# A change to a kernel

A Trainium2 kernel in raw Bass. Each change is traced through the code before it is run; then its result is given, and at the end why.

## The inputs

From the reference program:

~~~python
kernel_name = 'mk_decoder_postln_d1_seqx_r8_4ee709'
~~~

The reference program's inputs, by name, type and shape:

~~~text
x: float32 [2, 256, 128]
ctx_1024: float32 [2, 512, 128]
L0_attn_router_w: float32 [1, 128]
L0_attn_router_b: float32 [1]
L0_attn_wq: float32 [256, 128]
L0_attn_wk: float32 [256, 128]
L0_attn_wv: float32 [256, 128]
L0_xattn_Wq: float32 [16, 128, 8]
L0_xattn_bq: float32 [16, 8]
L0_xattn_Wk: float32 [16, 128, 8]
L0_xattn_bk: float32 [16, 8]
L0_xattn_Wv: float32 [16, 128, 8]
L0_xattn_bv: float32 [16, 8]
L0_xattn_Wo: float32 [128, 128]
L0_xattn_bo: float32 [128]
L0_ffn_Wg_s: float32 [256, 128]
L0_ffn_Wu_s: float32 [256, 128]
L0_ffn_Wd_s: float32 [128, 256]
L0_ffn_Wg: float32 [8, 256, 128]
L0_ffn_Wu: float32 [8, 256, 128]
L0_ffn_Wd: float32 [8, 128, 256]
L0_ffn_Wr: float32 [8, 128]
L0_ffn_rb: float32 [8]
~~~

## The kernel

This version passes the check below. Parts that the changes do not touch are left out, as marked.

~~~python
import numpy as np
import concourse.bass as bass
from concourse import mybir
from contextlib import ExitStack
F32 = mybir.dt.float32
F32R = mybir.dt.float32r
ALU = mybir.AluOpType
ACT = mybir.ActivationFunctionType
AX = mybir.AxisListType
P = 128
B, T, S, D = 2, 256, 512, 128
H, DH = 16, 8
INNER, EXPERTS = 256, 8
FFNS = EXPERTS + 1
TT, SC, IC = T // P, S // P, INNER // P
KEEP = T // 2
EPS = 1e-5
SCALE = 1.0 / float(np.sqrt(DH))
TINY = 1.2e-38
SETS = 4
I_OF = (0, 2, 1, 3)
BAND = 32
MAX_HI, MAX_LO = 24, 25
STEPS_ATT = B * H
UNITS = B * H
E_LAG = 7
PV_LAG = 8
E_BANKS = 3
FIRST_EXPERT = UNITS + PV_LAG
EARLY_UP = (FIRST_EXPERT - 2, FIRST_EXPERT - 1)
# ... lines 31 to 38 stand in the diff
    slots = []
    for n in range(FIRST_EXPERT):
# ... lines 41 to 43 left out
        slots += [("max", g) for g in range(B * SETS) if max_step(g) == n]
        slots += [(kind, 0) for kind, at in zip(CHAIN, CHAIN_AT[0]) if at == n]
# ... lines 46 to 52 stand in the diff
    ctx = ExitStack()
    with ctx:
        def sb(name, shape, dt=F32):
            return ctx.enter_context(nc.sbuf_tensor(name, shape, dt))
        def sem(name):
            return ctx.enter_context(nc.semaphore(name))
        x_sb = sb("x_sb", [P, B * TT, D])
        flip_sb = sb("flip_sb", [P, B * TT, D])
        row_sb = sb("row_sb", [P, D + 1])
        rw_w, rw_b = row_sb[:, 0:D], row_sb[:, D:D + 1]
        ctx_sb = sb("ctx_sb", [P, B * S])
        wqb_sb, wkb_sb = sb("wqb_sb", [P, P + 1]), sb("wkb_sb", [P, P + 1])
        wq_sb, bq_sb, wk_sb, bk_sb = wqb_sb[:, 0:P], wqb_sb[:, P:P + 1], wkb_sb[:, 0:P], wkb_sb[:, P:P + 1]
        wv_sb = sb("wv_sb", [P, H * DH])
# ... lines 67 to 74 left out
        wg_hi, wg_lo, wu_hi, wu_lo = (sb(n, [P, FFNS, INNER], F32R) for n in ("wg_hi", "wg_lo", "wu_hi", "wu_lo"))
        ident = sb("ident", [P, P])
# ... lines 77 to 84 stand in the diff
        rw_wide = sb("rw_wide", [P, B * TT, P])
        rw, rank, kept = (sb(n, [P, B * TT]) for n in ("rw", "rank", "kept"))
# ... lines 87 to 92 stand in the diff
        x1 = sb("x1", [P, B * TT, D])
        x1_bo = sb("x1_bo", [P, B * TT, D])
        x1t = sb("x1t", [P, B, T])
        k_hi, k_lo = sb("k_hi", [P, B, S], F32R), sb("k_lo", [P, B, S], F32R)
        q_hi, q_lo = sb("q_hi", [P, B, T], F32R), sb("q_lo", [P, B, T], F32R)
        k_band = sb("k_band", [P, B, SETS, S], F32R)
        q_band = sb("q_band", [P, B, SETS, T], F32R)
        q_max = sb("q_max", [P, 2, T], F32R)
        v_aug = sb("v_aug", [P, B, SC, H, 32])
# ... lines 102 to 108 left out
        x2 = sb("x2", [P, B * TT, D])
        x2t = sb("x2t", [P, B, T])
        x2t_hi, x2t_lo = sb("x2t_hi", [P, B, T], F32R), sb("x2t_lo", [P, B, T], F32R)
# ... lines 112 to 119 left out
        weight = sb("weight", [P, B, TT, EXPERTS])
# ... lines 121 to 123 left out
        hidden = ctx_sb[:, :].rearrange("p (f c t) -> p f c t", f=2, c=IC)
        out_sb = x1
        ring = [ctx.enter_context(nc.psum_tensor(f"ring{i}", [P, 2, 512], F32)) for i in range(2)]
# ... lines 127 to 136 stand in the diff
                                          "bias", "bv", "wg", "wu", "wd")}
        ident_ready, later_ready, sel_ready, one_rows_ready, ident_r_ready, wide_blank, ones_ready = (
            sem(n) for n in ("ident_ready", "later_ready", "sel_ready", "one_rows_ready", "ident_r_ready", "wide_blank",
# ... lines 140 to 146 stand in the diff
            sem(n) for n in ("q_full", "q_hi_ready", "q_lo_ready", "q_sel_full", "q_band_ready"))
        x1T_full, x1t_ready = sem("x1T_full"), sem("x1t_ready")
        shift_ready = sem("shift_ready")
        scores_full, maxima = sem("scores_full"), sem("maxima")
        slot_full, slot_act = sem("slot_full"), sem("slot_act")
# ... lines 152 to 154 left out
        var_ready, rstd_ready = sem("var_ready"), sem("rstd_ready")
        x1_ready, x1_bo_ready = sem("x1_ready"), sem("x1_bo_ready")
        h_ready, ht_ready, attn_ready = sem("h_ready"), sem("ht_ready"), sem("attn_ready")
        x2_ready, x2t_ready, x2t_hi_ready, x2t_split, logits_ready, e_neg_ready = (
            sem(n) for n in ("x2_ready", "x2t_ready", "x2t_hi_ready", "x2t_split", "logits_ready", "e_neg_ready"))
        w_lo = sem("w_lo")
# ... lines 161 to 170 stand in the diff
        @block.sync
# ... lines 172 to 179 stand in the diff
            load("flip1", flip_sb[:, TT:, :], x_flip[:, TT:, :])
            load("wg", wg_sb[:, :, :], w_gate)
# ... lines 182 to 189 left out
        def _(pool):
            steps = [0]
            def link(ins):
                steps[0] += 1
                ins.then_inc(pool_step, 1)
                pool.wait_ge(pool_step, steps[0])
            nc.gpsimd.memset(ident[:, :], 0.0)
            nc.gpsimd.memset(neg_half[:, :], -0.5)
            link(nc.gpsimd.memset(later[:, :, :], -TINY))
            nc.gpsimd.affine_select(out=ident[:, :], in_=ident[:, :], compare_op=ALU.not_equal, fill=1.0, base=0,
# ... lines 200 to 228 stand in the diff
                                    channel_multiplier=0).then_inc(earlier8_ready, 1)
            def residual_2():
                pool.wait_ge(ld["bias"], 16)
                for b in range(B):
                    pool.wait_ge(x1_ready, b + 1)
# ... lines 234 to 260 left out
            power(2, 0).then_inc(rstd_ready, 1)
            for f in range(B * FFNS):
                b, e = divmod(f, FFNS)
                if f == CHAIN_AT[1][2] + 1 - FIRST_EXPERT:
                    power(3, TT).then_inc(rstd_ready, 1)
# ... lines 266 to 271 stand in the diff
                    pool.wait_ge(added, m)
                x2_b = x2[:, TT * b:TT * b + TT, :].rearrange("p t d -> p (t d)")
                nc.gpsimd.tensor_tensor(x2_b, x2_b, scaled[:, m % 2, :], ALU.add).then_inc(added, 1)
        @block.scalar
        def _(act):
            def load(name, dst, src):
                act.dma_start(dst, src).then_inc(ld[name], 16)
# ... lines 279 to 282 left out
            load("bias", bias_sb[:, :], bv_bo_br[:, D:].to_broadcast([P, D + EXPERTS]))
            load("bv", bv_sb[:, :], bv_bo_br[:, 0:D].rearrange("o (p u) -> (o p) u", u=1))
# ... lines 285 to 290 stand in the diff
            def filled(item):
                act.wait_ge(slot_full, SLOT_OF[item] + 1)
                return slot_bank(item)
            def band_of(b, s, src):
# ... lines 295 to 304 stand in the diff
                    nc.scalar.copy(x1t[:, 0, :], x1T_bank[:, 0:T]).then_inc(x1t_ready, 1)
                else:
# ... lines 307 to 313 stand in the diff
                nc.scalar.activation(q_hi[:, b, :], src[:, 0:T], ACT.Identity, bias=bq_sb).then_inc(q_hi_ready, 1)
            def normalize_x1():
                act.wait_ge(shift_ready, 1)
                for t in range(TT):
                    last = nc.scalar.activation(x1[:, TT + t, :], pre_ln[:, TT + t, :], ACT.Identity, bias=shift[:, t:t + 1],
                                                scale=rstd[:, TT + t:TT + t + 1])
                last.then_inc(x1_ready, 1)
            def empty(item):
                kind, i = item
                src = filled(item)
                if kind in ("k0", "k1"):
                    band_of(int(kind == "k1"), i, src[:, :]).then_inc(slot_act, 1)
                elif kind == "q0":
# ... lines 327 to 337 stand in the diff
                    act.wait_ge(slot_full, SLOT_OF[("half", 4 * g - 5, 1)] + 1)
                nc.scalar.copy(q_max[:, g % 2, :], src[:, 0:T]).then_inc(slot_act, 1)
            def exps(u):
# ... lines 341 to 343 left out
                for half in range(2):
                    src = filled(("half", u, half))
                    nc.scalar.activation(probs[:, w % 3, 2 * jp + half, :, :], src[:, :].rearrange("p (c t) -> p c t", c=2),
                                         ACT.Exp, scale=SCALE).then_inc(slot_act, 1)
# ... lines 348 to 354 stand in the diff
                nc.scalar.activation(ht[:, :], e_bank[2][:, 0:T], ACT.Identity, bias=bv_sb[:, :]).then_inc(ht_ready, 1)
            def copy_x2t():
                act.wait_ge(chain_full, 4)
                nc.scalar.copy(x2t[:, 1, :], e_bank[2][:, 0:T]).then_inc(x2t_ready, 1)
                nc.scalar.copy(x2t_hi[:, 1, :], e_bank[2][:, 0:T]).then_inc(x2t_hi_ready, 1)
# ... lines 360 to 367 left out
            def scale_rows(f):
                b, e = divmod(f, FFNS)
                if e == FFNS - 1:
                    return
                act.wait_ge(y_full, f + 1)
                m, y = f - b, down_bank[f % 2]
                if m >= 2:
                    act.wait_ge(added, m - 1)
                if e == 0:
                    nc.scalar.activation(scaled[:, m % 2, :], y[:, 0:TT * D], ACT.Copy, scale=0.5).then_inc(scaled_ready, 1)
                else:
                    if e == 1:
                        act.wait_ge(weights_ready, b + 1)
                    for t in range(TT):
# ... lines 382 to 397 stand in the diff
                if 0 <= n - E_LAG < UNITS:
                    exps(n - E_LAG)
                for item in SIDE.get(n, ()):
                    if item[0] == "x1T":
                        copy_x1t(1)
                    elif item[0] == "q1":
# ... lines 404 to 410 stand in the diff
                        q_max_of(g)
            exp_logits(0)
# ... lines 413 to 415 left out
            for f in range(B * FFNS):
                n = FIRST_EXPERT + f
                if f and f + 1 < B * FFNS:
# ... lines 419 to 431 stand in the diff
            def link(ins):
                steps[0] += 1
                ins.then_inc(dve_step, 1)
                dve.wait_ge(dve_step, steps[0])
            def statistics_of(src, lo):
                for t in range(lo, lo + TT):
                    last = nc.vector.bn_stats(stats[:, t, :], src[:, t, :])
                link(last)
            def variance_of(lo, neg=False):
                for t in range(lo, lo + TT):
                    last = nc.vector.bn_aggr(moments[:, t, :], stats[:, t, :])
                link(last)
                if neg:
                    nc.vector.tensor_scalar(neg_mean[:, :], moments[:, lo:lo + TT, 0], -1.0, None, ALU.mult)
                nc.vector.tensor_scalar(var_eps[:, lo:lo + TT], moments[:, lo:lo + TT, 1], EPS, None,
                                        ALU.add).then_inc(var_ready, 1)
            def normalize(dst, src, lo, k, signal):
                dve.wait_ge(rstd_ready, k + 1)
                for t in range(lo, lo + TT):
                    last = nc.vector.tensor_scalar(dst[:, t, :], src[:, t, :], moments[:, t, 0:1], rstd[:, t:t + 1],
                                                   ALU.subtract, ALU.mult)
                last.then_inc(signal, 1)
            nc.vector.memset(warm[:, :], 0.0).then_inc(ready_to_warm, 1)
# ... lines 455 to 464 stand in the diff
                    dve.wait_ge(ld["row"], 16)
# ... lines 466 to 475 stand in the diff
                    dve.wait_ge(later_ready, 1)
                dve.wait_ge(rw_rows, b + 1)
                for t in range(TT):
                    last = nc.vector.scalar_tensor_tensor(out=junk[:, t, :], in0=rank_bank[b][:, 0:T],
# ... lines 480 to 491 stand in the diff
            def k_lo_of(b):
                dve.wait_ge(k_hi_ready, b + 1)
                nc.vector.scalar_tensor_tensor(out=k_lo[:, b, :], in0=k_bank[b], scalar=bk_sb,
                                               in1=k_hi[:, b, :].bitcast(F32), op0=ALU.add,
                                               op1=ALU.subtract).then_inc(k_lo_ready, 1)
            def q_lo_of(b):
                dve.wait_ge(q_hi_ready, b + 1)
                src = q_bank if b == 0 else slot_bank(("q1", 0))
# ... lines 500 to 517 stand in the diff
                else:
                    dve.wait_ge(chain_full, CHAIN.index(kind) + 1)
                return chain_bank(kind, b)
            def divide(b):
                src = chain_src("oT", b)[:, :].rearrange("p (t q x) -> p t q x", t=TT, x=32)
# ... lines 523 to 531 left out
            def attn_out(b):
# ... lines 533 to 539 left out
                statistics_of(pre_ln, lo)
                variance_of(lo)
# ... lines 542 to 555 stand in the diff
                for t in range(TT):
                    last = nc.vector.tensor_tensor(logits[:, t, :], src[:, EXPERTS * t:EXPERTS * (t + 1)], br_sb[:, :], ALU.add)
# ... lines 558 to 574 left out
            def silu_of(f):
# ... lines 576 to 578 left out
                nc.vector.scalar_tensor_tensor(out=silu2[:, f % 2, :], in0=tanh_sb[:, f % 2, :], scalar=1.0, in1=g_bank[f % 2],
                                               op0=ALU.add, op1=ALU.mult).then_inc(silu_done, 1)
            def hidden_of(f):
                dve.wait_ge(silu_done, f + 1)
                dve.wait_ge(u_full, f + 1)
                if f >= 2:
# ... lines 585 to 621 stand in the diff
            hidden_of(0)
            silu_of(1)
            hidden_of(1)
            for f in range(B * FFNS):
# ... lines 626 to 630 left out
                    divide(1)
# ... lines 632 to 640 stand in the diff
                    route(1)
                if f == FFNS - 1:
# ... lines 643 to 674 stand in the diff
                pe.wait_ge(rw_ready, b + 1)
                for t in range(TT):
                    last = nc.tensor.transpose(rank_bank[b][:, P * t:P * t + P], rw_wide[:, TT * b + t, :], ident[:, :])
                last.then_inc(rw_rows, 1)
# ... lines 679 to 683 left out
            def q_proj_into(dst, b):
# ... lines 685 to 687 left out
                else:
                    pe.wait_ge(slot_act, taken_by_act(("x1T", 1)))
                return nc.tensor.matmul(dst[:, 0:T], wq_sb, x1t[:, b, :], start=True, stop=True)
            pe.wait_ge(ones_ready, 1)
            keep_busy(e_bank[2], 16)
# ... lines 693 to 729 stand in the diff
                                            start=True, stop=True, tile_position=(band.start, 0))
                last.then_inc(scores_full, 1)
# ... lines 732 to 742 stand in the diff
                        pe.wait_ge(slot_act, taken_by_act(SLOTS[i - E_BANKS]))
# ... lines 744 to 830 left out
            def up(f):
                b, e = divmod(f, FFNS)
# ... lines 833 to 847 stand in the diff
                e = f % FFNS
                pe.wait_ge(hidden_ready, f + 1)
# ... lines 850 to 856 stand in the diff
                        pe.wait_ge(scaled_ready, f - 2 - (f - 2) // FFNS + 1)
                for t in range(TT):
# ... lines 859 to 864 stand in the diff
                dst = take_slot(item)
                if kind in ("k0", "k1"):
# ... lines 867 to 869 left out
                elif kind == "q1s":
                    for s in (2 * i, 2 * i + 1):
                        last = q_select_into(dst[:, T * (s % 2):T * (s % 2) + T], 1, s)
                elif kind == "x1T":
# ... lines 874 to 885 stand in the diff
                if n < STEPS_ATT:
# ... lines 887 to 892 stand in the diff
                    if n == max_step(g):
# ... lines 894 to 946 left out
~~~

## The check

Each version is built for the chip and then run in the instruction-level simulator with its race detector on. The run must end, and the outputs must be finite and agree with the reference within bounds. A version can fail by a data race, a semaphore race, a deadlock, NaN or inf, wrong values, a read of memory that it has not written, or a refusal by the build. The simulator fills memory that was never written with NaN and refuses most reads of bytes that still belong to an earlier tile.

## Change 1, to the kernel above

~~~diff
--- before.py
+++ after.py
@@ -31,8 +31,8 @@
 STEPS = FIRST_EXPERT + B * FFNS
 def max_step(g):
     return 6 if g == 0 else 4 * g + 5
-SIDE = {0: (("k0", 3), ("q0", 2)), 1: (("k1", 0), ("q0", 3)), 2: (("v", 0), ("k1", 1)), 3: (("k1", 2),), 4: (("x1T", 1), ("v", 1)),
-        5: (("q1", 0), ("k1", 3)), E_LAG: (("q1s", 0), ("q1s", 1))}
+SIDE = {0: (("k0", 1),), 1: (("k0", 2), ("q0", 1)), 2: (("k1", 0), ("q0", 2)), 3: (("k0", 3), ("q0", 3)), 4: (("k1", 1),),
+        5: (("x1T", 1), ("k1", 2)), 6: (("q1", 0), ("k1", 3)), 8: (("q1s", 0),), 9: (("q1s", 1),)}
 CHAIN = ("oT", "hT", "attn", "x2T", "router")
 CHAIN_AT = ((32, 33, 34, 36, 37), tuple(FIRST_EXPERT + f for f in (1, 2, 3, 5, 6)))
 def e_ring():
@@ -46,7 +46,7 @@
     return slots
 SLOTS = e_ring()
 SLOT_OF = {item: i for i, item in enumerate(SLOTS)}
-BY_ACT = ("half", "max", "k0", "q0", "k1", "v", "x1T", "q1s")
+BY_ACT = ("half", "max", "k0", "q0", "k1", "x1T", "q1s")
 def taken_by_act(item):
     return sum(before[0] in BY_ACT for before in SLOTS[:SLOT_OF[item] + 1])
 def decoder_layer(nc, x_rows, x_flip, row_router, ctx_t, wq_bq, wk_bk, wv, wo_wr, bv_bo_br, w_gate, w_up, w_down, out):
@@ -77,8 +77,11 @@
         ident_r = sb("ident_r", [P, P], F32R)
         later = sb("later", [P, TT, T])
         earlier8 = sb("earlier8", [P, TT, EXPERTS, EXPERTS])
-        all_one = sb("all_one", [P, P])
-        sel_k_hi, sel_k_lo, sel_q_hi, sel_q_lo = (sb(n, [P, H, 4, DH], F32R) for n in ("sel_k_hi", "sel_k_lo", "sel_q_hi", "sel_q_lo"))
+        all_one = sb("all_one", [P, T])
+        sel = sb("sel", [P, H, 9, DH], F32R)
+        SEL_Q_HI, SEL_Q_LO, SEL_K_HI, SEL_K_LO = 0, 2, 4, 5
+        wq_band, bq_band = sb("wq_band", [P, 4, 4, DH]), sb("bq_band", [P, 4, 4, DH])
+        neg_lo = sb("neg_lo", [P, 1])
         one_rows = sb("one_rows", [P, 1])
         neg_half = sb("neg_half", [P, TT])
         warm = sb("warm", [P, 1])
@@ -87,6 +90,12 @@
         junk = sb("junk", [P, TT, T])
         stats = sb("stats", [P, B * TT, 6])
         moments = sb("moments", [P, B * TT, 2])
+        x_sum = sb("x_sum", [P, TT, D])
+        stats_2 = sb("stats_2", [P, 2 * TT, 6])
+        moments_2 = sb("moments_2", [P, 2, TT, 2])
+        var_eps_2 = sb("var_eps_2", [P, 2, TT])
+        apart = sb("apart", [P, TT, 2])
+        picked = sb("picked", [P, TT, 2])
         var_eps, rstd = sb("var_eps", [P, B * TT]), sb("rstd", [P, B * TT])
         neg_mean, shift = sb("neg_mean", [P, TT]), sb("shift", [P, TT])
         pre_ln = sb("pre_ln", [P, B * TT, D])
@@ -127,10 +136,9 @@
         e_bank = [ctx.enter_context(nc.psum_tensor(f"e_bank{i}", [P, 512], F32)) for i in range(E_BANKS)]
         o_bank = ctx.enter_context(nc.psum_tensor("o_bank", [P, 512], F32))
         k_bank = (ring[1][:, 0, :], ring[1][:, 1, :])
-        k_sel_bank = (ring[0][:, 0, :], ring[0][:, 1, :], o_bank[:, :])
-        q0_sel_bank = (e_bank[0], e_bank[2])
-        rank_bank = (e_bank[0], e_bank[1])
-        x1T_bank, q_bank = e_bank[2], e_bank[0]
+        v_bank = (ring[0][:, 0, :], ring[0][:, 1, :])
+        rank_bank = (e_bank[0], o_bank)
+        x1T_bank, q_first, q_bank = e_bank[2], e_bank[0][:, 0:T], e_bank[1][:, 0:T]
         g_bank, u_bank = (ring[0][:, 0, :], ring[1][:, 0, :]), (ring[0][:, 1, :], ring[1][:, 1, :])
         down_bank = (e_bank[0], e_bank[1])
         ld = {n: sem("ld_" + n) for n in ("row", "x0", "x1", "flip0", "flip1", "ctx0", "ctx1", "wk", "wv", "wq", "wo",
@@ -140,7 +148,10 @@
                              "ones_ready"))
         earlier8_ready = sem("earlier8_ready")
         v_zero, v_blank = sem("v_zero"), sem("v_blank")
-        rw_ready, rw_rows, ready_to_warm, rank_done = (sem(n) for n in ("rw_ready", "rw_rows", "ready_to_warm", "rank_done"))
+        rw_dots, rw_ready, rw_rows, ready_to_warm, rank_done = (
+            sem(n) for n in ("rw_dots", "rw_ready", "rw_rows", "ready_to_warm", "rank_done"))
+        rstd_2_ready, band_zero, q_first_ready = sem("rstd_2_ready"), sem("band_zero"), sem("q_first_ready")
+        v_full, v_ready = sem("v_full"), sem("v_ready")
         k_full, k_hi_ready, k_lo_ready, k_sel_full, k_band_ready = (
             sem(n) for n in ("k_full", "k_hi_ready", "k_lo_ready", "k_sel_full", "k_band_ready"))
         q_full, q_hi_ready, q_lo_ready, q_sel_full, q_band_ready = (
@@ -161,10 +172,11 @@
         g_full, u_full, y_full = sem("g_full"), sem("u_full"), sem("y_full")
         tanh_done, silu_done, hidden_ready, y_free = (sem(n) for n in ("tanh_done", "silu_done", "hidden_ready", "y_free"))
         scaled_ready, added, weights_ready = sem("scaled_ready"), sem("added"), sem("weights_ready")
+        first_rows_full = sem("first_rows_full")
         out_ready, stored = sem("out_ready"), sem("stored")
         dve_step, pool_step = sem("dve_step"), sem("pool_step")
         def slot_bank(item):
-            return e_bank[SLOT_OF[item] % E_BANKS]
+            return e_bank[(SLOT_OF[item] + 2) % E_BANKS]
         def chain_bank(kind, b):
             return slot_bank((kind, 0)) if b == 0 else e_bank[2]
         block = ctx.enter_context(nc.Block())
@@ -172,8 +184,8 @@
         def _(sp):
             def load(name, dst, src):
                 sp.dma_start(dst, src).then_inc(ld[name], 16)
+            load("row", row_sb[:, :], row_router.to_broadcast([P, D + 1]))
             load("x0", x_sb[:, 0:TT, :], x_rows[:, 0:TT, :])
-            load("row", row_sb[:, :], row_router.to_broadcast([P, D + 1]))
             load("flip0", flip_sb[:, 0:TT, :], x_flip[:, 0:TT, :])
             load("wq", wqb_sb[:, :], wq_bq)
             load("x1", x_sb[:, TT:, :], x_rows[:, TT:, :])
@@ -200,29 +212,23 @@
                                     pattern=[[-1, P]], channel_multiplier=1).then_inc(ident_ready, 1)
             nc.gpsimd.affine_select(out=later[:, :, :], in_=later[:, :, :], compare_op=ALU.is_gt, fill=0.0,
                                     base=0, pattern=[[P, TT], [-1, T]], channel_multiplier=1).then_inc(later_ready, 1)
-            for tile in (sel_k_hi, sel_k_lo, sel_q_hi, sel_q_lo):
-                last = nc.gpsimd.memset(tile[:, :, :, :].bitcast(F32), 0.0)
-            link(last)
+            link(nc.gpsimd.memset(sel[:, :, :, :].bitcast(F32), 0.0))
             pool.wait_ge(ident_ready, 1)
-            ident_hk = ident[:, :].rearrange("p (k h) -> p h k", h=H)
-            for tile, slot in ((sel_k_hi, 0), (sel_k_hi, 2), (sel_k_lo, 1), (sel_q_hi, 0), (sel_q_hi, 1), (sel_q_lo, 2)):
-                nc.gpsimd.tensor_copy(tile[:, :, slot, :], ident_hk).then_inc(sel_ready, 1)
+            own = ident[:, :].rearrange("p (k h) -> p h k", h=H).unsqueeze(2).to_broadcast([P, H, 2, DH])
+            nc.gpsimd.tensor_copy(sel[:, :, 4:7:2, :], own).then_inc(sel_ready, 1)
+            nc.gpsimd.tensor_copy(sel[:, :, 0:2, :], own).then_inc(sel_ready, 1)
             def power(k, lo, n=TT):
                 pool.wait_ge(var_ready, k + 1)
                 return nc.gpsimd.tensor_tensor(rstd[:, lo:lo + n], var_eps[:, lo:lo + n], neg_half[:, 0:n], ALU.pow)
-            def v_ones(b):
-                for a in range(2):
-                    nc.gpsimd.memset(v_aug[:, b, :, 8 * a:8 * a + 8, 16 + DH * a:16 + DH * (a + 1)], 1.0).then_inc(v_blank, 1)
+            pool.wait_ge(var_ready, 1)
+            nc.gpsimd.tensor_tensor(var_eps_2[:, :, :], var_eps_2[:, :, :], neg_half[:, :].unsqueeze(1).to_broadcast([P, 2, TT]),
+                                    ALU.pow).then_inc(rstd_2_ready, 1)
+            pool.wait_ge(x1_ready, 1)
             nc.gpsimd.tensor_copy(ident_r[:, :], ident[:, :]).then_inc(ident_r_ready, 1)
             nc.gpsimd.memset(max_wide[:, :, :, :, :].bitcast(F32), 0.0).then_inc(wide_blank, 1)
-            pool.wait_ge(v_zero, 1)
-            v_ones(0)
-            power(0, 0).then_inc(rstd_ready, 1)
             power(1, TT).then_inc(rstd_ready, 1)
-            pool.wait_ge(rstd_ready, 2)
+            pool.wait_ge(rstd_ready, 1)
             nc.gpsimd.tensor_tensor(shift[:, :], neg_mean[:, :], rstd[:, TT:2 * TT], ALU.mult).then_inc(shift_ready, 1)
-            pool.wait_ge(v_zero, 2)
-            v_ones(1)
             link(nc.gpsimd.memset(earlier8[:, :, :, :], 1.0))
             nc.gpsimd.affine_select(out=earlier8[:, :, :, :], in_=earlier8[:, :, :, :], compare_op=ALU.is_gt, fill=0.0,
                                     base=0, pattern=[[0, TT], [1, EXPERTS], [-1, EXPERTS]],
@@ -266,6 +272,8 @@
                 if e == FFNS - 1:
                     power(4 + b, TT * b).then_inc(rstd_ready, 1)
                     continue
+                if f == B * FFNS - 2:
+                    continue
                 m = f - b
                 pool.wait_ge(scaled_ready, m + 1)
                 if m:
@@ -285,6 +293,19 @@
             load("wo", wor_sb[:, :], wo_wr)
             act.wait_ge(ready_to_warm, 1)
             nc.scalar.activation(warm[:, :], warm[:, :], ACT.Exp)
+            def v_ones(b):
+                act.wait_ge(v_zero, b + 1)
+                for a in range(2):
+                    nc.scalar.copy(v_aug[:, b, :, 8 * a:8 * a + 8, 16 + DH * a:16 + DH * (a + 1)],
+                                   all_one[:, 0:H // 2 * DH].rearrange("p (h k) -> p h k", k=DH).unsqueeze(1).to_broadcast(
+                                       [P, SC, H // 2, DH]))
+            def first_band_weights():
+                act.wait_ge(ld["wq"], 16)
+                act.wait_ge(band_zero, 2)
+                nc.scalar.copy(wq_band[:, :, 0:3, :], wq_sb.rearrange("p (k h) -> p h k", h=H)[:, 0:4, :].unsqueeze(2).to_broadcast(
+                    [P, 4, 3, DH])).then_inc(q_first_ready, 1)
+                nc.scalar.activation(bq_band[:, :, 0:3, :], ident[:, :].rearrange("p (k h) -> p h k", h=H)[:, 0:4, :].unsqueeze(
+                    2).to_broadcast([P, 4, 3, DH]), ACT.Copy, scale=bq_sb).then_inc(q_first_ready, 1)
             def k_hi_of(b):
                 act.wait_ge(k_full, b + 1)
                 nc.scalar.activation(k_hi[:, b, :], k_bank[b], ACT.Identity, bias=bk_sb).then_inc(k_hi_ready, 1)
@@ -295,10 +316,20 @@
                 return nc.scalar.activation(k_band[:, b, s, :], src, ACT.Identity, bias=one_rows[:, :])
             def k_band_of(s):
                 act.wait_ge(k_sel_full, s + 1)
-                band_of(0, s, k_sel_bank[s]).then_inc(k_band_ready, 1)
-            def q_band_of(s):
-                act.wait_ge(q_sel_full, s + 1)
-                nc.scalar.copy(q_band[:, 0, s, :], q0_sel_bank[s][:, 0:T]).then_inc(q_band_ready, 1)
+                band_of(0, s, o_bank[:, :]).then_inc(k_band_ready, 1)
+            def v_of(b):
+                act.wait_ge(v_full, b + 1)
+                v = v_bank[b].rearrange("p (c a h k) -> p c a h k", c=SC, a=2, k=DH)
+                nc.scalar.copy(v_aug[:, b, :, 0:8, 0:DH], v[:, :, 0, :, :])
+                nc.scalar.copy(v_aug[:, b, :, 8:16, DH:2 * DH], v[:, :, 1, :, :]).then_inc(v_ready, 1)
+            def q_first_hi():
+                act.wait_ge(q_full, 1)
+                nc.scalar.copy(q_band[:, 0, 0, :], q_first).then_inc(q_first_ready, 1)
+            def spread_weights():
+                act.wait_ge(rw_dots, 1)
+                for t in range(TT, 2 * TT):
+                    last = nc.scalar.activation(rw_wide[:, t, :], all_one[:, 0:P], ACT.Copy, scale=rw[:, t:t + 1])
+                last.then_inc(rw_ready, 1)
             def copy_x1t(b):
                 if b == 0:
                     act.wait_ge(x1T_full, 1)
@@ -307,7 +338,7 @@
                     nc.scalar.copy(x1t[:, 1, :], filled(("x1T", 1))[:, 0:T]).then_inc(slot_act, 1)
             def q_hi_of(b):
                 if b == 0:
-                    act.wait_ge(q_full, 1)
+                    act.wait_ge(q_full, 2)
                     src = q_bank
                 else:
                     src = filled(("q1", 0))
@@ -327,11 +358,6 @@
                     nc.scalar.copy(q_band[:, 0, i, :], src[:, 0:T]).then_inc(slot_act, 1)
                 elif kind == "q1s":
                     nc.scalar.copy(q_band[:, 1, 2 * i:2 * i + 2, :].rearrange("p s t -> p (s t)"), src[:, :]).then_inc(slot_act, 1)
-                elif kind == "v":
-                    act.wait_ge(v_blank, 2 * (i + 1))
-                    v = src[:, :].rearrange("p (c a h k) -> p c a h k", c=SC, a=2, k=DH)
-                    nc.scalar.copy(v_aug[:, i, :, 0:8, 0:DH], v[:, :, 0, :, :])
-                    nc.scalar.copy(v_aug[:, i, :, 8:16, DH:2 * DH], v[:, :, 1, :, :]).then_inc(slot_act, 1)
             def q_max_of(g):
                 src = filled(("max", g))
                 if g >= 2:
@@ -348,7 +374,7 @@
             def copy_o(pair):
                 act.wait_ge(pv_done, 4 * (pair + 1))
                 if pair >= 2:
-                    act.wait_ge(h_ready, 1)
+                    act.wait_ge(slot_full, SLOT_OF[("oT", 0)] + 1)
                 nc.scalar.copy(o_sb[:, pair % 2, :], o_bank[:, 0:T]).then_inc(o_moved, 1)
             def copy_ht():
                 act.wait_ge(chain_full, 2)
@@ -382,16 +408,18 @@
                         last = nc.scalar.activation(scaled[:, m % 2, D * t:D * t + D], y[:, D * t:D * t + D],
                                                     ACT.Copy, scale=weight[:, b, t, e - 1:e])
                     last.then_inc(scaled_ready, 1)
+            first_band_weights()
+            v_ones(0)
+            v_ones(1)
             k_hi_of(0)
             k_hi_of(1)
+            v_of(0)
+            copy_x1t(0)
+            v_of(1)
+            q_first_hi()
             act.wait_ge(one_rows_ready, 1)
             k_band_of(0)
-            copy_x1t(0)
-            k_band_of(1)
             q_hi_of(0)
-            k_band_of(2)
-            q_band_of(0)
-            q_band_of(1)
             for n in range(FIRST_EXPERT):
                 if n in (17, 25, 33):
                     copy_o((n - 17) // 8)
@@ -404,7 +432,9 @@
                         q_hi_of(1)
                     else:
                         empty(item)
-                if n == 3:
+                if n == 0:
+                    spread_weights()
+                if n == 4:
                     normalize_x1()
                 for g in range(B * SETS):
                     if n == max_step(g):
@@ -419,13 +449,12 @@
                     tanh_of(f + 1)
                 if n == CHAIN_AT[1][4] + 2:
                     exp_logits(1)
-                if f:
+                if f and f < B * FFNS - 1:
                     scale_rows(f - 1)
                 if n == CHAIN_AT[1][1] + 1:
                     copy_ht()
                 if n == CHAIN_AT[1][3] + 1:
                     copy_x2t()
-            scale_rows(B * FFNS - 1)
         @block.vector
         def _(dve):
             steps = [0]
@@ -455,10 +484,13 @@
             nc.vector.memset(all_one[:, :], 1.0).then_inc(ones_ready, 1)
             for b in range(B):
                 nc.vector.memset(v_aug[:, b, :, :, :], 0.0).then_inc(v_zero, 1)
+            for tile in (wq_band, bq_band):
+                nc.vector.memset(tile[:, :, :, :], 0.0).then_inc(band_zero, 1)
             dve.wait_ge(ident_ready, 1)
-            nc.vector.tensor_reduce(one_rows[:, :], ident[:, :].rearrange("p (j r) -> p j r", r=BAND)[:, :, MAX_HI:], AX.XY,
-                                    ALU.add).then_inc(one_rows_ready, 1)
-            def row_weights(b):
+            band_rows = ident[:, :].rearrange("p (j r) -> p j r", r=BAND)
+            nc.vector.tensor_reduce(one_rows[:, :], band_rows[:, :, MAX_HI:], AX.XY, ALU.add).then_inc(one_rows_ready, 1)
+            link(nc.vector.tensor_reduce(neg_lo[:, :], band_rows[:, :, 2 * DH:3 * DH], AX.XY, ALU.add, negate=True))
+            def row_dots(b):
                 dve.wait_ge(ld[f"x{b}"], 16)
                 lo = TT * b
                 if b == 0:
@@ -466,10 +498,7 @@
                 for t in range(lo, lo + TT):
                     last = nc.vector.tensor_tensor_reduce(junk[:, t - lo, 0:D], x_sb[:, t, :], rw_w, 1.0, rw_b, ALU.mult,
                                                           ALU.add, rw[:, t:t + 1])
-                link(last)
-                for t in range(lo, lo + TT):
-                    last = nc.vector.tensor_scalar(rw_wide[:, t, :], all_one[:, :], rw[:, t:t + 1], None, ALU.mult)
-                last.then_inc(rw_ready, 1)
+                return last
             def rank_rows(b):
                 lo = TT * b
                 if b == 0:
@@ -480,12 +509,13 @@
                                                           scalar=rw[:, lo + t:lo + t + 1], in1=later[:, t, :], op0=ALU.subtract,
                                                           op1=ALU.is_gt, accum_out=rank[:, lo + t:lo + t + 1])
                 last.then_inc(rank_done, 1)
-            def residual_1(b):
+            def kept_rows(b):
                 lo = TT * b
                 dve.wait_ge(rank_done, b + 1)
                 link(nc.vector.tensor_scalar(kept[:, lo:lo + TT], rank[:, lo:lo + TT], KEEP - 0.5, None, ALU.is_lt))
+            def residual_1(b):
                 dve.wait_ge(ld[f"flip{b}"], 16)
-                for t in range(lo, lo + TT):
+                for t in range(TT * b, TT * b + TT):
                     last = nc.vector.scalar_tensor_tensor(out=pre_ln[:, t, :], in0=flip_sb[:, t, :], scalar=kept[:, t:t + 1],
                                                           in1=x_sb[:, t, :], op0=ALU.mult, op1=ALU.add)
                 link(last)
@@ -500,18 +530,44 @@
                 nc.vector.scalar_tensor_tensor(out=q_lo[:, b, :], in0=src[:, 0:T], scalar=bq_sb,
                                                in1=q_hi[:, b, :].bitcast(F32), op0=ALU.add,
                                                op1=ALU.subtract).then_inc(q_lo_ready, 1)
-            row_weights(0)
+            def q_first_band():
+                dve.wait_ge(q_first_ready, 3)
+                nc.vector.scalar_tensor_tensor(out=q_band[:, 0, 0, :], in0=q_band[:, 0, 0, :].bitcast(F32), scalar=neg_lo[:, :],
+                                               in1=q_first, op0=ALU.mult, op1=ALU.add).then_inc(q_band_ready, 1)
+            dve.wait_ge(ld["x0"], 16)
+            for t in range(TT):
+                last = nc.vector.bn_stats(stats_2[:, t, :], x_sb[:, t, :])
+            link(row_dots(0))
+            for t in range(TT):
+                last = nc.vector.tensor_scalar(rw_wide[:, t, :], all_one[:, 0:P], rw[:, t:t + 1], None, ALU.mult)
+            last.then_inc(rw_ready, 1)
+            dve.wait_ge(ld["flip0"], 16)
+            link(nc.vector.tensor_tensor(x_sum[:, :, :], x_sb[:, 0:TT, :], flip_sb[:, 0:TT, :], ALU.add))
+            for t in range(TT):
+                last = nc.vector.bn_stats(stats_2[:, TT + t, :], x_sum[:, t, :])
+            link(last)
+            for i in range(2):
+                for t in range(TT):
+                    last = nc.vector.bn_aggr(moments_2[:, i, t, :], stats_2[:, TT * i + t, :])
+            link(last)
+            nc.vector.tensor_scalar(var_eps_2[:, :, :], moments_2[:, :, :, 1], EPS, None, ALU.add).then_inc(var_ready, 1)
             rank_rows(0)
+            dve.wait_ge(rstd_2_ready, 1)
+            nc.vector.tensor_copy(moments_2[:, :, :, 1], var_eps_2[:, :, :])
+            kept_rows(0)
+            link(nc.vector.tensor_tensor(apart[:, :, :], moments_2[:, 1, :, :], moments_2[:, 0, :, :], ALU.subtract))
+            for t in range(TT):
+                nc.vector.scalar_tensor_tensor(out=picked[:, t, :], in0=apart[:, t, :], scalar=kept[:, t:t + 1],
+                                               in1=moments_2[:, 0, t, :], op0=ALU.mult, op1=ALU.add)
             residual_1(0)
-            statistics_of(pre_ln, 0)
-            variance_of(0)
+            for t in range(TT):
+                last = nc.vector.tensor_scalar(x1[:, t, :], pre_ln[:, t, :], picked[:, t, 0:1], picked[:, t, 1:2],
+                                               ALU.subtract, ALU.mult)
+            last.then_inc(x1_ready, 1)
             k_lo_of(0)
-            normalize(x1, pre_ln, 0, 0, x1_ready)
-            row_weights(1)
-            rank_rows(1)
-            q_lo_of(0)
             k_lo_of(1)
-            residual_1(1)
+            q_first_band()
+            row_dots(1).then_inc(rw_dots, 1)
             def chain_src(kind, b):
                 if b == 0:
                     dve.wait_ge(slot_full, SLOT_OF[(kind, 0)] + 1)
@@ -542,14 +598,17 @@
             def copy_ht():
                 src = chain_src("hT", 0)
                 nc.vector.tensor_scalar(ht[:, :], src[:, 0:T], bv_sb[:, :], None, ALU.add).then_inc(ht_ready, 1)
-            def copy_x2t():
+            def split_x2t():
                 src = chain_src("x2T", 0)
+                nc.vector.tensor_copy(x2t_hi[:, 0, :], src[:, 0:T]).then_inc(x2t_hi_ready, 1)
+                dve.wait_ge(x2t_hi_ready, 1)
+                nc.vector.tensor_tensor(x2t_lo[:, 0, :], src[:, 0:T], x2t_hi[:, 0, :].bitcast(F32),
+                                        ALU.subtract).then_inc(x2t_split, 1)
                 nc.vector.tensor_copy(x2t[:, 0, :], src[:, 0:T]).then_inc(x2t_ready, 1)
-                nc.vector.tensor_copy(x2t_hi[:, 0, :], src[:, 0:T]).then_inc(x2t_hi_ready, 1)
-            def x2_low(b):
-                dve.wait_ge(x2t_ready, b + 1)
-                dve.wait_ge(x2t_hi_ready, b + 1)
-                nc.vector.tensor_tensor(x2t_lo[:, b, :], x2t[:, b, :], x2t_hi[:, b, :].bitcast(F32),
+            def x2_low():
+                dve.wait_ge(x2t_ready, 2)
+                dve.wait_ge(x2t_hi_ready, 2)
+                nc.vector.tensor_tensor(x2t_lo[:, 1, :], x2t[:, 1, :], x2t_hi[:, 1, :].bitcast(F32),
                                         ALU.subtract).then_inc(x2t_split, 1)
             def add_router_bias(b):
                 src = chain_src("router", b)
@@ -585,37 +644,60 @@
                     dve.wait_ge(y_full, f - 1)
                 nc.vector.tensor_tensor(hidden[:, f % 2, :, :].rearrange("p c t -> p (c t)"), u_bank[f % 2], silu2[:, f % 2, :],
                                         ALU.mult).then_inc(hidden_ready, 1)
+            def add_rows(b, t, e, src, dst):
+                return nc.vector.scalar_tensor_tensor(out=dst[:, TT * b + t, :], in0=src[:, D * t:D * (t + 1)],
+                                                      scalar=weight[:, b, t, e - 1:e], in1=x2[:, TT * b + t, :],
+                                                      op0=ALU.mult, op1=ALU.add)
+            def add_last_but_one():
+                f = B * FFNS - 2
+                dve.wait_ge(y_full, f + 1)
+                dve.wait_ge(added, B * EXPERTS - 1)
+                for t in range(TT):
+                    last = add_rows(1, t, EXPERTS - 1, down_bank[f % 2], x2)
+                link(last)
             def finish(b):
                 f = FFNS * (b + 1) - 1
-                dve.wait_ge(y_full, f + 1)
-                dve.wait_ge(added, EXPERTS * (b + 1))
-                for t in range(TT):
-                    last = nc.vector.scalar_tensor_tensor(
-                        out=pre_ln[:, TT * b + t, :], in0=down_bank[f % 2][:, D * t:D * (t + 1)],
-                        scalar=weight[:, b, t, EXPERTS - 1:EXPERTS], in1=x2[:, TT * b + t, :], op0=ALU.mult, op1=ALU.add)
-                last.then_inc(y_free, 1)
-                dve.wait_ge(y_free, b + 1)
-                statistics_of(pre_ln, TT * b)
+                src = down_bank[f % 2]
+                if b == 0:
+                    dve.wait_ge(added, EXPERTS)
+                for t in range(TT):
+                    if b == 1 and t == 0:
+                        dve.wait_ge(first_rows_full, 1)
+                    else:
+                        dve.wait_ge(y_full, f + 1)
+                    last = add_rows(b, t, EXPERTS, src, pre_ln)
+                    if t == TT - 1:
+                        last.then_inc(y_free, 1)
+                        dve.wait_ge(y_free, b + 1)
+                    else:
+                        link(last)
+                    last = nc.vector.bn_stats(stats[:, TT * b + t, :], pre_ln[:, TT * b + t, :])
+                link(last)
                 variance_of(TT * b)
             def out_of(b):
-                normalize(out_sb, pre_ln, TT * b, 4 + b, out_ready)
+                normalize(out_sb, pre_ln, TT * b, 3 + b, out_ready)
             for n in range(STEPS_ATT):
                 g, t, jp = n // 4, n // 2 % 2, n % 2
                 dve.wait_ge(scores_full, n + 1)
                 nc.vector.tensor_reduce(neg_max[:, g, t, 2 * jp:2 * jp + 2], ring[n % 2][:, :, :], AX.X,
                                         ALU.max, negate=True).then_inc(maxima, 1)
                 if n == 0:
+                    q_lo_of(0)
+                if n == 1:
+                    rank_rows(1)
+                if n == 2:
+                    kept_rows(1)
+                    residual_1(1)
                     statistics_of(pre_ln, TT)
                     variance_of(TT, neg=True)
-                if n == 5:
+                if n == 6:
                     q_lo_of(1)
             divide(0)
             dve.wait_ge(ld["bv"], 16)
             copy_ht()
             attn_out(0)
-            normalize(x2, pre_ln, 0, 2, x2_ready)
-            copy_x2t()
-            x2_low(0)
+            normalize(x2, pre_ln, 0, 1, x2_ready)
+            split_x2t()
             add_router_bias(0)
             route(0)
             silu_of(0)
@@ -632,9 +714,9 @@
                 if n == CHAIN_AT[1][2]:
                     attn_out(1)
                 if n == CHAIN_AT[1][2] + 1:
-                    normalize(x2, pre_ln, TT, 3, x2_ready)
+                    normalize(x2, pre_ln, TT, 2, x2_ready)
                 if n == CHAIN_AT[1][3]:
-                    x2_low(1)
+                    x2_low()
                 if n == CHAIN_AT[1][4]:
                     add_router_bias(1)
                 if n == CHAIN_AT[1][4] + 1:
@@ -643,32 +725,37 @@
                     finish(0)
                 if f == FFNS:
                     out_of(0)
+            add_last_but_one()
             finish(1)
             out_of(1)
         @block.tensor
         def _(pe):
             def keep_busy(dst, count):
                 for _ in range(count):
-                    nc.tensor.matmul(dst[:, 0:P], all_one[:, :], all_one[:, :], start=True, stop=True)
+                    nc.tensor.matmul(dst[:, 0:P], all_one[:, 0:P], all_one[:, 0:P], start=True, stop=True)
             def k_proj(b):
                 pe.wait_ge(ld[f"ctx{b}"], 16)
                 if b == 0:
                     pe.wait_ge(ld["wk"], 16)
                 nc.tensor.matmul(k_bank[b], wk_sb, ctx_sb[:, S * b:S * b + S], start=True, stop=True).then_inc(k_full, 1)
+            def selection(window, s):
+                i = I_OF[s]
+                return sel[:, 4 * i:4 * i + 4, window:window + 4, :].rearrange("p h n k -> p h (n k)")
             def k_select_into(dst, b, s):
                 pe.wait_ge(k_lo_ready, b + 1)
-                i = I_OF[s]
-                for k, (sel, part) in enumerate(((sel_k_hi, k_hi), (sel_k_lo, k_lo))):
-                    last = nc.tensor.matmul(dst, sel[:, 4 * i:4 * i + 4, :, :].rearrange("p h n k -> p (h n k)"),
-                                            part[:, b, :], start=(k == 0), stop=(k == 1))
-                return last
+                nc.tensor.matmul(dst, selection(SEL_K_HI, s), k_hi[:, b, :], start=True, stop=False)
+                return nc.tensor.matmul(dst, selection(SEL_K_LO, s), k_lo[:, b, :], start=False, stop=True)
             def q_select_into(dst, b, s):
                 pe.wait_ge(q_lo_ready, b + 1)
-                i = I_OF[s]
-                for k, (sel, part) in enumerate(((sel_q_hi, q_hi), (sel_q_lo, q_lo))):
-                    last = nc.tensor.matmul(dst, sel[:, 4 * i:4 * i + 4, :, :].rearrange("p h n k -> p (h n k)"), part[:, b, :],
-                                            start=(k == 0), stop=(k == 1))
-                return last
+                nc.tensor.matmul(dst, selection(SEL_Q_HI, s), q_hi[:, b, :], start=True, stop=False)
+                return nc.tensor.matmul(dst, selection(SEL_Q_LO, s), q_lo[:, b, :], start=False, stop=True)
+            def v_proj(b):
+                if b == 0:
+                    pe.wait_ge(ld["wv"], 16)
+                for c in range(SC):
+                    last = nc.tensor.matmul(v_bank[b][:, P * c:P * c + P], ctx_sb[:, S * b + P * c:S * b + P * c + P],
+                                            wv_sb[:, :], start=True, stop=True)
+                last.then_inc(v_full, 1)
             def spread_rows(b):
                 if b == 0:
                     pe.wait_ge(ident_ready, 1)
@@ -693,37 +780,37 @@
             spread_rows(0)
             k_proj(0)
             k_proj(1)
-            keep_busy(e_bank[2], 4)
-            pe.wait_ge(sel_ready, 6)
-            k_select_into(k_sel_bank[0], 0, 0).then_inc(k_sel_full, 1)
-            k_select_into(k_sel_bank[1], 0, 1).then_inc(k_sel_full, 1)
+            v_proj(0)
+            v_proj(1)
+            pe.wait_ge(q_first_ready, 2)
+            pe.wait_ge(rank_done, 1)
+            nc.tensor.matmul(q_first, bq_band[:, :, :, :].rearrange("p h n k -> p (h n k)"), all_one[:, :], start=True, stop=False)
             x1_transposed_into(x1T_bank, 0).then_inc(x1T_full, 1)
             keep_busy(e_bank[1], 1)
-            spread_rows(1)
+            pe.wait_ge(x1t_ready, 1)
+            nc.tensor.matmul(q_first, wq_band[:, :, :, :].rearrange("p h n k -> p (h n k)"), x1t[:, 0, :], start=False,
+                             stop=True).then_inc(q_full, 1)
+            pe.wait_ge(sel_ready, 2)
+            k_select_into(o_bank[:, :], 0, 0).then_inc(k_sel_full, 1)
             q_proj_into(q_bank, 0).then_inc(q_full, 1)
-            k_select_into(k_sel_bank[2], 0, 2).then_inc(k_sel_full, 1)
-            pe.wait_ge(rank_done, 1)
-            for s in range(2):
-                q_select_into(q0_sel_bank[s][:, 0:T], 0, s).then_inc(q_sel_full, 1)
             def scores(n):
                 dst = ring[n % 2]
                 if n >= 2:
                     pe.wait_ge(maxima, n - 1)
-                if n < 2:
-                    pe.wait_ge(k_band_ready, 2)
+                if n == 0:
+                    pe.wait_ge(v_ready, 2)
                 if n == 1:
                     pe.wait_ge(k_lo_ready, 2)
                 g, t, jp = n // 4, n // 2 % 2, n % 2
                 b, s = divmod(g, SETS)
                 if n % 4 == 0:
-                    if g < 3:
-                        pe.wait_ge(k_band_ready, g + 1)
+                    if g == 0:
+                        pe.wait_ge(k_band_ready, 1)
+                        pe.wait_ge(q_band_ready, 1)
+                    elif b == 0:
+                        pe.wait_ge(slot_act, max(taken_by_act(("k0", s)), taken_by_act(("q0", s))))
                     else:
-                        pe.wait_ge(slot_act, taken_by_act(("k0", 3) if b == 0 else ("k1", s)))
-                    if g < 2:
-                        pe.wait_ge(q_band_ready, g + 1)
-                    else:
-                        pe.wait_ge(slot_act, taken_by_act(("q0", s) if b == 0 else ("q1s", s // 2)))
+                        pe.wait_ge(slot_act, max(taken_by_act(("k1", s)), taken_by_act(("q1s", s // 2))))
                 for jj in range(2):
                     band = slice(BAND * (2 * jp + jj), BAND * (2 * jp + jj) + BAND)
                     last = nc.tensor.matmul(dst[:, jj, :], q_band[band, b, s, P * t:P * t + P], k_band[band, b, s, :],
@@ -732,11 +819,11 @@
             def take_slot(item):
                 i = SLOT_OF[item]
                 if i == 0:
+                    pe.wait_ge(x1t_ready, 1)
+                elif i == 1:
                     pe.wait_ge(q_band_ready, 1)
-                elif i == 1:
-                    pe.wait_ge(rank_done, 2)
                 elif i == 2:
-                    pe.wait_ge(q_band_ready, 2)
+                    pe.wait_ge(q_lo_ready, 1)
                 else:
                     kind = SLOTS[i - E_BANKS][0]
                     if kind in BY_ACT:
@@ -833,15 +920,16 @@
                 if f == 0:
                     pe.wait_ge(w_lo, 2 * FFNS)
                     pe.wait_ge(maxima, STEPS_ATT)
-                pe.wait_ge(x2t_split, b + 1)
+                pe.wait_ge(x2t_hi_ready, b + 1)
                 for hi, lo, dst, full, used in ((wg_hi, wg_lo, g_bank, g_full, silu_done),
                                                 (wu_hi, wu_lo, u_bank, u_full, hidden_ready)):
                     if f >= 2:
                         pe.wait_ge(used, f - 1)
-                    for c in range(IC):
-                        col = slice(P * c, P * c + P)
-                        for k, (w, x) in enumerate(((hi, x2t_hi), (hi, x2t_lo), (lo, x2t_hi))):
-                            last = nc.tensor.matmul(dst[f % 2][:, T * c:T * c + T], w[:, e, col], x[:, b, :],
+                    for k, (w, x) in enumerate(((hi, x2t_hi), (lo, x2t_hi), (hi, x2t_lo))):
+                        if k == 2:
+                            pe.wait_ge(x2t_split, b + 1)
+                        for c in range(IC):
+                            last = nc.tensor.matmul(dst[f % 2][:, T * c:T * c + T], w[:, e, P * c:P * c + P], x[:, b, :],
                                                     start=(k == 0), stop=(k == 2))
                     last.then_inc(full, 1)
             def down(f):
@@ -850,7 +938,7 @@
                 if f == 0:
                     pe.wait_ge(ld["wd"], 16)
                     pe.wait_ge(slot_act, taken_by_act(SLOTS[-1]))
-                elif f >= 2:
+                elif f >= 2 and f < B * FFNS:
                     if (f - 2) % FFNS == FFNS - 1:
                         pe.wait_ge(y_free, (f - 2) // FFNS + 1)
                     else:
@@ -859,6 +947,8 @@
                     for c in range(IC):
                         last = nc.tensor.matmul(down_bank[f % 2][:, D * t:D * t + D], hidden[:, f % 2, c, P * t:P * t + P],
                                                 wd_sb[:, e, c, :], start=(c == 0), stop=(c == IC - 1))
+                    if f == B * FFNS - 1 and t == 0:
+                        last.then_inc(first_rows_full, 1)
                 last.then_inc(y_full, 1)
             def side(item):
                 kind, i = item
@@ -874,12 +964,6 @@
                     last = x1_transposed_into(dst, 1)
                 elif kind == "q1":
                     last = q_proj_into(dst, 1)
-                elif kind == "v":
-                    if i == 0:
-                        pe.wait_ge(ld["wv"], 16)
-                    for c in range(SC):
-                        last = nc.tensor.matmul(dst[:, P * c:P * c + P], ctx_sb[:, S * i + P * c:S * i + P * c + P],
-                                                wv_sb[:, :], start=True, stop=True)
                 last.then_inc(slot_full, 1)
             chain = (outputs_transposed, rows_transposed, attn_out, x2_transposed, router)
             for n in range(STEPS):
@@ -887,6 +971,9 @@
                     scores(n)
                 if 0 <= n - E_LAG < UNITS:
                     scores_t(n - E_LAG)
+                if n == 1:
+                    pe.wait_ge(k_band_ready, 1)
+                    spread_rows(1)
                 for item in SIDE.get(n, ()):
                     side(item)
                 for g in range(B * SETS):
~~~

### Trace

1. Hunks in order.
- SIDE re-timed, `v` leaves SIDE and `BY_ACT`.
- `all_one` becomes [P, T]; four selectors merge into `sel` [P, H, 9, DH]; new `wq_band`, `bq_band`, `neg_lo`, and `x_sum`, `stats_2`, `moments_2`, `var_eps_2`, `apart`, `picked`.
- Banks: `v_bank` on ring[0], `rank_bank` on e_bank[0] and o_bank, `q_first` e_bank[0], `q_bank` e_bank[1], `slot_bank` shifted by 2.
- Semaphores: `rw_dots`, `rstd_2_ready`, `band_zero`, `q_first_ready`, `v_full`, `v_ready`, `first_rows_full`.
- SP: `row` loads first. Pool: `sel` build, new pow, `v_ones` removed, f = 16 skipped.
- ACT: `v_ones`, `first_band_weights`, `v_of`, `q_first_hi`, `spread_weights`, new prologue; last `scale_rows` calls dropped.
- DVE: split statistics, `q_first_band`, `split_x2t`, `add_last_but_one`, `finish` by row tile.
- PE: new prologue, `spread_rows(1)` at n = 1, `up` reordered, `down` signals its first half.

2. Selection windows. `own` is written at slots 4, 6 and at 0, 1 of nine. Window 0 gives own, own, 0, 0; window 2 gives 0, 0, own, 0; window 4 gives own, 0, own, 0; window 5 gives 0, own, 0, 0. These equal the old tiles with slots (0,1), (2), (0,2), (1). Two increments of `sel_ready` meet `pe.wait_ge(sel_ready, 2)`. Closed.

3. Slots. Slot 0 is e_bank[2], slot 1 e_bank[0], slot 2 e_bank[1]. `x1T_bank` is released by `x1t_ready` 1, `q_first` by `q_band_ready` 1, `q_bank` by `q_lo_ready` 1. Each wait matches the last reader of that bank. The body of `e_ring` is partly left out, so the order of slots within a step is not checkable here.

4. Rank in o_bank. PE writes it in `k_select_into(o_bank[:, :], 0, 0)`, ACT reads it for `k_band_ready`, and at n = 1 PE has `pe.wait_ge(k_band_ready, 1)` before `spread_rows(1)`. DVE reads it in `rank_rows(1)` after step 1, and at step 2 `kept_rows(1)` waits `rank_done` 2 before later `maxima`. `scores(8)` waits `maxima` 7, so PV writes, from n = 9 on, come after. Closed. No cycle: `spread_rows(1)` needs `rw_ready` 2, from ACT at n = 0, which needs `rw_dots`, issued by DVE before its loop.

5. `rw_ready` has two sources. DVE posts the first; ACT posts the second only after `act.wait_ge(rw_dots, 1)`. DVE has by then passed `rw_rows` 1 in `rank_rows(0)`, which itself follows the first increment. No swap.

6. Statistics counts. `var_ready`: 1 from `var_eps_2`, 2 from `variance_of(TT, neg=True)`, 3 and 4 from `attn_out`, 5 and 6 from `finish`. `power(1..5)` waits 2 to 6. `rstd_ready` then runs 1 to 5; `normalize` with k = 1, 2, 3, 4 waits 2 to 5. Closed.

7. Tail counts. ACT calls `scale_rows(0)` to `scale_rows(15)`, of which f = 8 returns, so `scaled_ready` reaches 15. `down(17)` waits 15 - 15 // 9 + 1 = 15. Pool skips 8, 16 and 17, so `added` reaches 15, which `dve.wait_ge(added, B * EXPERTS - 1)` meets. Closed.

8. `first_band_weights`, the first call in the ACT body after the loads and the warm `Exp`. It waits `act.wait_ge(ld["wq"], 16)` and `act.wait_ge(band_zero, 2)`. The first copy reads `wq_sb`: covered by the load. The second reads `ident[:, :].rearrange(...)[:, 0:4, :]`, with `scale=bq_sb`. Who wrote `ident`? Pool: `nc.gpsimd.memset(ident[:, :], 0.0)` and then an `affine_select` with `.then_inc(ident_ready, 1)`.

9. Does either wait carry `ident_ready`? `ld["wq"]` comes from an SP DMA with no wait shown ahead of it. `band_zero` comes from the DVE memsets of `wq_band` and `bq_band`, and the DVE line `dve.wait_ge(ident_ready, 1)` stands after those memsets. So `band_zero` 2 says nothing about Pool. The earlier ACT wait, `ready_to_warm`, is the first DVE memset. Nothing printed in the ACT queue before the read waits on Pool. The gaps before it are in the load list and between function definitions; those lines cannot be read here.

10. The Trainium skill's architecture overview states that the engines run in parallel and synchronize only through semaphores. The wq DMA may usually outlast two Pool instructions, but that is timing, not order. The ACT read of `ident` and the Pool write are unordered on every schedule, as a happens-before question. `bq_band` feeds the first `q_first` matmul, so a stale read would also damage the query bias.

11. The other ACT reads in the prologue. `v_ones` reads `all_one` after `v_zero`, whose memsets follow the `all_one` memset on DVE's strict FIFO queue. `spread_weights` reads `rw` after `rw_dots`. `k_band_of(0)` waits `one_rows_ready`. These have their writers covered; step 9 stands alone among them.

12. `v_bank`. PE writes ring[0] and posts `v_full`; ACT reads and posts `v_ready`; `scores(0)` waits `v_ready` 2. The columns filled by `v_ones` and `v_of` are disjoint. Ring[1] holds k, freed by `k_lo_ready` 2 at n = 1. Closed.

13. `q_first` group. `bq_band` matmul starts it after `rank_done` 1, so DVE's reads of e_bank[0] are over; the intervening PE writes go to e_bank[2] and e_bank[1], leaving its bits alone. `neg_lo` is -1 in rows 16 to 23 of each band, so DVE forms q minus hi there. Arithmetic holds.

14. `down(17)` and `finish(1)`. PE posts `first_rows_full` after row tile 0, then writes columns 128 to 255 of e_bank[1] for tile 1. DVE waits only `first_rows_full` and reads columns 0 to 127 of e_bank[1]. The columns are disjoint but the bank and all quadrants are the same. The Trainium skill's PSUM page says a TensorE write and a VectorE read in one bank and quadrant at once collide, even on disjoint columns. No wait separates them. This is a second conflict, late in the run.

15. Weighing. Counts and banks of the prologue otherwise close. The first fault met is ACT reading `ident` with no path from Pool's `ident_ready`; the shared bank in `finish(1)` comes much later. Both are of one kind. The forecast is a data race reported on `ident` between Pool's write and ACT's `bq_band` activation. The remaining doubt is an unseen ACT wait in the omitted lines.

Verdict before the run: it fails with a data race (chance of passing: 9 in 100).

### Result

The version was refused by the build.

~~~text
AssertionError: matmul: the stationary operand (lhsT) lowers to [[1152, 128], [72, 4], [1, 32]], which must be a [K, M] pattern with exactly one free dimension (got 3 dims including the partition dim); slice or rearrange lhsT so its free dims merge (the compiler back end: "RHS AP can only have one free dimension")
  line 1031, in kernel: decoder_layer(nc, *args)
  line 731, in decoder_layer: @block.tensor
  line 794, in _: k_select_into(o_bank[:, :], 0, 0).then_inc(k_sel_full, 1)
  line 746, in k_select_into: nc.tensor.matmul(dst, selection(SEL_K_HI, s), k_hi[:, b, :], start=True, stop=False)
~~~

## Trying a fix

The build refuses the lhsT of `k_select_into`: [1152, 128] is the partition dim (16 * 9 * 8 elements), [72, 4] the four heads and [1, 32] a window of four slots. `sel` has nine slots per head, so heads lie 9 * 8 = 72 apart, while `selection` takes only 32 elements of each; `(h n k)` cannot merge. Step 2 checked the values of the windows, not this. The `sel` line of the change set it off, and `q_select_into` has the same slip. A repair needs the 128 elements of each selection to merge into one free dimension. Three blocks of four slots per head give that: own at slots 0, 1; at 0, 2; at 1. Starting the last block one slot early gives the query low pattern. Steps 9 and 14 also stand: ACT reads `ident` unordered, and `finish(1)` reads a bank that PE is writing.

~~~diff
--- before.py
+++ after.py
@@ -79,6 +79,6 @@
         earlier8 = sb("earlier8", [P, TT, EXPERTS, EXPERTS])
         all_one = sb("all_one", [P, T])
-        sel = sb("sel", [P, H, 9, DH], F32R)
-        SEL_Q_HI, SEL_Q_LO, SEL_K_HI, SEL_K_LO = 0, 2, 4, 5
+        sel = sb("sel", [P, 3 * H, 4, DH], F32R)
+        SEL_Q_HI, SEL_Q_LO, SEL_K_HI, SEL_K_LO = 0, 8 * H - 1, 4 * H, 8 * H
         wq_band, bq_band = sb("wq_band", [P, 4, 4, DH]), sb("bq_band", [P, 4, 4, DH])
         neg_lo = sb("neg_lo", [P, 1])
@@ -178,4 +178,6 @@
         def slot_bank(item):
             return e_bank[(SLOT_OF[item] + 2) % E_BANKS]
+        def rows_bank(f, t):
+            return e_bank[2] if f == B * FFNS - 1 and t == TT - 1 else down_bank[f % 2]
         def chain_bank(kind, b):
             return slot_bank((kind, 0)) if b == 0 else e_bank[2]
@@ -215,7 +217,9 @@
             link(nc.gpsimd.memset(sel[:, :, :, :].bitcast(F32), 0.0))
             pool.wait_ge(ident_ready, 1)
-            own = ident[:, :].rearrange("p (k h) -> p h k", h=H).unsqueeze(2).to_broadcast([P, H, 2, DH])
-            nc.gpsimd.tensor_copy(sel[:, :, 4:7:2, :], own).then_inc(sel_ready, 1)
-            nc.gpsimd.tensor_copy(sel[:, :, 0:2, :], own).then_inc(sel_ready, 1)
+            ident_hk = ident[:, :].rearrange("p (k h) -> p h k", h=H)
+            own = ident_hk.unsqueeze(2).to_broadcast([P, H, 2, DH])
+            nc.gpsimd.tensor_copy(sel[:, H:2 * H, 0:3:2, :], own).then_inc(sel_ready, 1)
+            nc.gpsimd.tensor_copy(sel[:, 2 * H:3 * H, 1, :], ident_hk).then_inc(sel_ready, 1)
+            nc.gpsimd.tensor_copy(sel[:, 0:H, 0:2, :], own).then_inc(sel_ready, 1)
             def power(k, lo, n=TT):
                 pool.wait_ge(var_ready, k + 1)
@@ -303,4 +307,5 @@
                 act.wait_ge(ld["wq"], 16)
                 act.wait_ge(band_zero, 2)
+                act.wait_ge(ident_ready, 1)
                 nc.scalar.copy(wq_band[:, :, 0:3, :], wq_sb.rearrange("p (k h) -> p h k", h=H)[:, 0:4, :].unsqueeze(2).to_broadcast(
                     [P, 4, 3, DH])).then_inc(q_first_ready, 1)
@@ -658,5 +663,4 @@
             def finish(b):
                 f = FFNS * (b + 1) - 1
-                src = down_bank[f % 2]
                 if b == 0:
                     dve.wait_ge(added, EXPERTS)
@@ -666,5 +670,5 @@
                     else:
                         dve.wait_ge(y_full, f + 1)
-                    last = add_rows(b, t, EXPERTS, src, pre_ln)
+                    last = add_rows(b, t, EXPERTS, rows_bank(f, t), pre_ln)
                     if t == TT - 1:
                         last.then_inc(y_free, 1)
@@ -740,6 +744,6 @@
                 nc.tensor.matmul(k_bank[b], wk_sb, ctx_sb[:, S * b:S * b + S], start=True, stop=True).then_inc(k_full, 1)
             def selection(window, s):
-                i = I_OF[s]
-                return sel[:, 4 * i:4 * i + 4, window:window + 4, :].rearrange("p h n k -> p h (n k)")
+                lo = DH * (window + 16 * I_OF[s])
+                return sel[:, :, :, :].rearrange("p h n k -> p (h n k)")[:, lo:lo + P]
             def k_select_into(dst, b, s):
                 pe.wait_ge(k_lo_ready, b + 1)
@@ -791,5 +795,5 @@
             nc.tensor.matmul(q_first, wq_band[:, :, :, :].rearrange("p h n k -> p (h n k)"), x1t[:, 0, :], start=False,
                              stop=True).then_inc(q_full, 1)
-            pe.wait_ge(sel_ready, 2)
+            pe.wait_ge(sel_ready, 3)
             k_select_into(o_bank[:, :], 0, 0).then_inc(k_sel_full, 1)
             q_proj_into(q_bank, 0).then_inc(q_full, 1)
@@ -946,5 +950,5 @@
                 for t in range(TT):
                     for c in range(IC):
-                        last = nc.tensor.matmul(down_bank[f % 2][:, D * t:D * t + D], hidden[:, f % 2, c, P * t:P * t + P],
+                        last = nc.tensor.matmul(rows_bank(f, t)[:, D * t:D * t + D], hidden[:, f % 2, c, P * t:P * t + P],
                                                 wd_sb[:, e, c, :], start=(c == 0), stop=(c == IC - 1))
                     if f == B * FFNS - 1 and t == 0:
~~~

Every selection is now one run of 128 elements, and three increments meet the wait for 3. The slot before the last block is a zero slot 3, so the early start stays clean. `sel` takes 6144 bytes per partition, more than 4608 but less than the former 8192. The `ident_ready` wait orders ACT, and the last row tile uses `e_bank[2]`, likely free since the second router. Left-out slot code or another AP refusal may still fail it. Chance of passing: 70 in 100.

The patched version stopped with an error in the simulator.

~~~text
RuntimeError: I-1660: start=True matmul into ring0 clears the has_written bits of its PSUM bank on partitions 0-127 while an accumulation group is still open there (no stop=True yet): that group's next start=False matmul would overwrite its partial sums instead of accumulating
~~~

### A second try, on top of the first

The refusal of lhsT is gone; the simulator got past it and met another fault that it hid. The message names ring0 and partitions 0-127: a start=True matmul clears the bits of a whole bank while a group there is open. That is `up(f)`, with `g_bank[0]` as `ring[0][:, 0, :]`. The change put the loop over `k` outside the loop over `c`. At k = 0, c = 0 opens a group in columns 0 to 255 and c = 1 starts another in columns 256 to 511 of that bank; stop comes only at k = 2, so the next product for c = 0 would overwrite its sum. One group must close before the next starts. Making `c` the outer loop again gives that for both gate and up banks. The high products first and the late wait for `x2t_split` remain.

~~~diff
--- before.py
+++ after.py
@@ -930,8 +930,8 @@
                     if f >= 2:
                         pe.wait_ge(used, f - 1)
-                    for k, (w, x) in enumerate(((hi, x2t_hi), (lo, x2t_hi), (hi, x2t_lo))):
-                        if k == 2:
-                            pe.wait_ge(x2t_split, b + 1)
-                        for c in range(IC):
+                    for c in range(IC):
+                        for k, (w, x) in enumerate(((hi, x2t_hi), (lo, x2t_hi), (hi, x2t_lo))):
+                            if k == 2:
+                                pe.wait_ge(x2t_split, b + 1)
                             last = nc.tensor.matmul(dst[f % 2][:, T * c:T * c + T], w[:, e, P * c:P * c + P], x[:, b, :],
                                                     start=(k == 0), stop=(k == 2))
~~~

Each group of three products now starts and stops before the next in its bank starts, and the last matmul still carries the `g_full` or `u_full` increment, so counts stay. `q_first` stays open only across writes to other banks, and `down` closes each tile. The repeated wait on `x2t_split` is harmless. What the stop hid lies after the first expert: the last rows in `e_bank[2]`, and the tail counts, which add up on paper. Chance of passing: 80 in 100.

The patched version passed the check.

The run confirms that both faults are gone: selections build and each group in `up` closes before the next starts. The patched version was not run on a chip. The patch cures them; it gives up the two-copy build of `sel` and, in the gate bank, two of the four products that stood before the first wait for `x2t_split`. The up bank's products come after that wait in both orders. The second try's "One group must close before the next starts" is stricter than the chip's rule: by the skill's PSUM page, `start=True` on only the first product issued in the bank would also keep both sums on a chip, since the two groups write disjoint columns. That form was not run. The `ident_ready` wait and `rows_bank` were not tested alone, so no run proves them. That `e_bank[2]` is free rests partly on left-out lines, as the first forecast's "likely" admits.

## Why change 1 failed

Two rules decide the case. The build's message asks for a stationary operand with exactly one free dimension. Before the change each selector tile had four slots per head, all of them read, so head, slot and column merged into one run of 128.

The second rule is the Trainium skill's, on its PSUM page: two accumulation groups open at once in one bank and quadrant cannot both begin with `first_mm`, since the later one clears the earlier one's bits for the whole bank, whatever columns it writes. Before the change `c` was the outer loop, so the group of one column half had stopped before the other half's began.

On a chip. The build refuses this version, so no program exists and nothing reaches a chip.

The trace in hindsight. Step 2 is where the refusal was missed. It checked the contents of the windows, rightly, and wrote "Closed" without lowering the slice as an operand: the head step was computable from `sb("sel", [P, H, 9, DH], F32R)`, and the removed code used `(h n k)`.

Step 1 lists `up` as reordered, but no later step checks that hunk. The first try left it alone too, and the simulator stopped there. Step 13 had asked the right question for `q_first`, whether other writes leave the bits of an open group alone. Put to `up`, it finds the second column half at once.

Steps 9 and 14 named two conflicts that no run shows. The patched version orders the first with `act.wait_ge(ident_ready, 1)` and moves the last row tile to `e_bank[2]` for the second. Step 15 ranked faults of the run without first checking that the program builds.

To carry over. When selector tiles are packed into one wider tile and read through a sliding window, lower each stationary slice to its steps and counts: the outer step must equal the inner run, or the matmul gets a second free dimension and the build refuses it. When a matmul loop is reordered, check that no `start=True` matmul falls in a bank and quadrant where another group still has products to add.
